# A change to a kernel

A Trainium2 kernel in raw Bass. Each change is traced through the code before it is run; then its result is given, and at the end why.

## The inputs

From the reference program:

~~~python
kernel_name = 'mk_flamingo_gated_d2_seqx_r8_944c7f'
~~~

The reference program's inputs, by name, type and shape:

~~~text
x: float32 [4, 256, 256]
ctx_2048: float32 [4, 256, 256]
mask_BxS2_ik0: int32 [4, 256]
g_xattn: float32 [2]
g_ffn: float32 [2]
L0_xattn_Wq: float32 [256, 256]
L0_xattn_bq: float32 [256]
L0_xattn_Wk: float32 [256, 256]
L0_xattn_bk: float32 [256]
L0_xattn_Wv: float32 [256, 256]
L0_xattn_bv: float32 [256]
L0_xattn_Wo: float32 [256, 256]
L0_xattn_bo: float32 [256]
L0_xattn_ln_gamma: float32 [256]
L0_xattn_ln_beta: float32 [256]
L0_xattn_residual_scale: float32 []
L0_ffn_W1: float32 [7, 256, 256]
L0_ffn_Wg: float32 [7, 256, 256]
L0_ffn_W2: float32 [7, 256, 256]
L0_ffn_Ws1: float32 [256, 256]
L0_ffn_Wsg: float32 [256, 256]
L0_ffn_Ws2: float32 [256, 256]
L0_ffn_gate_w: float32 [256, 7]
L0_ffn_gate_b: float32 [7]
L0_ffn_biases: float32 [7]
L1_xattn_Wi: float32 [768, 16]
L1_xattn_bi: float32 [16]
L1_xattn_Wf: float32 [768, 16]
L1_xattn_bf: float32 [16]
L1_xattn_ln_scale: float32 [256]
L1_ffn_w_gate: float32 [1024, 256]
L1_ffn_w_up: float32 [1024, 256]
L1_ffn_w_down: float32 [256, 1024]
~~~

## The kernel

This version passes the check below. Parts that the changes do not touch are left out, as marked.

~~~python
from contextlib import ExitStack
import numpy as np
import concourse.bass as bass
from concourse import mybir
P = 128
F32, F32R, BF16, U32, I32, F8 = (mybir.dt.float32, mybir.dt.float32r, mybir.dt.bfloat16, mybir.dt.uint32, mybir.dt.int32,
                                 mybir.dt.float8e4)
ALU = mybir.AluOpType
ACT = mybir.ActivationFunctionType
AX = mybir.AxisListType
K_TERM = (0, 0, 0, 1, 1, 1, 2, 2)
Q_TERM = (0, 1, 2, 0, 1, 2, 0, 1)
# ... lines 13 to 19 left out
    def add(self, instruction):
        instruction.then_inc(self.sem, 1)
        self.n += 1
        return self.n
    def wait(self, n=None):
        self.engine.wait_ge(self.sem, self.n if n is None else n)
TURNS = [("ctx", 0, 0), ("ctx", 0, 1), ("w", 0), ("w", 1), ("x", 0, 0), ("x", 0, 1), ("w", 2), ("w", 3),
         ("ctx", 1, 0), ("ctx", 1, 1), ("x", 1, 0), ("x", 1, 1)]
TURN_BANK = (0, 1, 2, 3, 0, 1, 4, 5, 4, 5, 4, 5)
# ... lines 29 to 54 left out
def step_order(NX):
    st = lambda name, *ix: [(name, i) for i in (ix or (0,))]
    plan = st("key_masks") + st("ln_in", 0) + st("ln_root", 0) + st("turn", 0, 1, 2) + st("bias_turn") + st("project", 0) + st("turn", 3)
# ... lines 58 to 74 left out
    plan += flat(first[:2]) + st("project", 3) + st("turn", 6, 7) + st("ln_in", 1) + st("ln_root", 1) + flat(first[2:]) + st("v_project", 0)
    plan += st("ln_out", 1) + flat(attention(1)) + st("v_project", 1) + st("tanh")
    plan += weave(attention(2), st("turn", 8, 9)) + weave(attention(3), st("turn", 10, 11))
    end = attention_end(3)
    plan += end[0] + end[1] + st("project", 4) + end[2] + st("project", 5) + end[3] + end[4] + st("project", 6) + end[5]
    plan += st("delta_in", 0) + st("delta_root", 0) + st("project", 7) + st("v_project", 2, 3) + st("score", 16, 17)
    plan += st("delta_mid", 0) + st("delta_out", 0) + st("score", 18, 19) + st("ln_in", 2) + st("score", 20, 21) + st("ln_root", 2)
    plan += st("ln_out", 2) + st("score", 22, 23) + st("clamp", 16, 17, 18, 19) + st("xt", 0) + st("route", 0) + st("x_split", 0)
    rest = [st("values", 4) + st("clamp", 20, 21) + st("values_copy", 4) + st("route_rank", 0), st("clamp", 22, 23) + st("route_weigh", 0)]
    def expert(k, mx=None):
        now = st("gate", 2 * k) + st("up", 2 * k)
        if SPLIT_FROM < k + 1 < 2 * NX:
            now += st("w_split", k + 1)
        if k:
            now += st("out", 2 * k - 2)
        if mx is not None and mx < 12:
            now += st("mx_quantise", mx)
        now += st("gate", 2 * k + 1)
        if mx is not None and mx < 12:
            now += st("mx_grids", mx)
        now += st("up", 2 * k + 1)
        if mx is not None and mx > 0:
            now += st("mx_turn", mx - 1)
        if k:
# ... lines 99 to 105 stand in the diff
    def cells(g, first=0):
        units = []
        for j in range(4):
            w = 4 * g + j
            u = st("cell_score", w)
            if w % 16 == 0:
                u = st("cell_exponent", w) + u
            if w % 16 < 15:
                u = u + st("cell_exponent", w + 1)
            if g > first:
                if j == 1:
                    u = st("cell_values", g - 1) + u + st("cell_values_copy", g - 1)
                if j == 3:
                    u = st("turn3", g - 1) + u + st("cell_normalise", g - 1)
            if g % 4 == 0:
                u = [[], st("turn_gates", g // 4), st("spread", g // 4), st("state", g // 2)][j] + u
            if g % 4 == 1 and j == 2:
                u = st("state", g // 2 + 1) + u
            units.append(u)
        return units
    def cells_end(g):
        return [st("cell_values", g) + st("cell_values_copy", g), st("turn3", g) + st("cell_normalise", g)]
    def prepare(n):
        return st("ln_in", 4 + n) + st("ln_root", 4 + n) + st("ln_out", 4 + n) + st("xt", 2 + n) + st("q_high", 2 * n, 2 * n + 1) \
# ... lines 130 to 136 stand in the diff
    plan += weave(expert(14, 11) + expert(15, 12), finish(0))
    plan += st("out", 30, 31) + st("quantise", 0) + st("accumulate", 30, 31)
    line = [(1, 0), (2, 1), (3, 2), (4, None), (5, 3), (6, 4), (7, 5), (8, 6), (9, 7)]
    def stage_d(j):
# ... lines 141 to 146 left out
        part = lambda hf: [] if tile is None else st("gate_up", 2 * tile + hf) + st("product", 2 * tile + hf)
        turn_early = j >= 2 and j - 2 < len(line) and line[j - 2] is not None and line[j - 2][1] is None
        early, late = (now("q_turn", 2), []) if turn_early else ([], now("q_turn", 2))
        return [now("last", 4, True) + early, part(0), part(1) + late, now("quantise", 0) + now("down", 3, True)]
    ready = prepare(1)
    plan += st("q_turn", 0) + ready[:3] + flat(stage_d(0)[:3]) + ready[3:] + flat(stage_d(0)[3:])
    plan += flat(stage_d(1) + stage_d(2)[:3])
    plan += weave(flat([cells(g, 4) for g in range(4, 8)]), [[]] + stage_d(2)[3:]) + flat(cells_end(7))
    plan += weave(finish(1), stage_d(3)[:3]) + flat(stage_d(3)[3:])
    plan += flat(flat([stage_d(j) for j in range(4, len(line) + 4)]))
    return plan
def flamingo_layers(nc, a, out):
    B, S, D = a["x"].shape
    NT = B * S // P
    KC = D // P
    H = 16
    HD = D // H
    HC = H // KC
    NE = a["L0_ffn_W1"].shape[0]
    TOP = 3
    NI = a["L1_ffn_w_gate"].shape[0]
    HALF = 512
    NH = B * S // HALF
    TH = HALF // P
    VS = HD + 1
    LN_EPS, CELL_EPS = 1e-5, 1e-6
    with ExitStack() as ctx_:
# ... lines 174 to 182 left out
        ctx = sb("ctx", [P, NT, D])
        ctxT = sb("ctxT", [P, KC, NT * P])
        xnT = sb("xnT", [P, KC, NT * P])
        tok = sb("tok", [P, NT, D])
# ... lines 187 to 197 left out
        vaug = sb("vaug", [P, NT, H * VS + 15])
        pvs = sb("pvs", [P, 2, 512])
        rsum = sb("rsum", [P, 2, 16])
# ... lines 201 to 209 left out
        mt = sb("mt", [P, 2, 512])
# ... lines 211 to 222 left out
        qstate = probs[:, :, 4:6, S:S + P]
# ... lines 224 to 227 left out
        arows = sb("arows", [P, 4, D])
        bv, bo, lng, lnb = (arows[:, q, :] for q in range(4))
        lsc = sb("lsc", [P, D])
# ... lines 231 to 242 left out
        wgi = sb("wgi", [P, 3, KC, 2, H])
        wgate = sb("wgate", [P, 4, 2, 32])
        bif = sb("bif", [P, 2])
        st = sb("st", [P, NT, 6])
# ... lines 247 to 254 left out
        cmp_ = sb("cmp_", [P, 2, TH, NE, NE])
        cw = sb("cw", [P, NT, NE + 1])
        gtmp = sb("gtmp", [P, 6, S])
# ... lines 258 to 264 stand in the diff
        wexpf = wexp[:, :, :, :, :].rearrange("p w j c d -> p (w j c d)")
        xqT = wexpf[:, 0:1024].bitcast(BF16).rearrange("p (c t) -> p c t", c=KC)
        inter = wexpf[:, 1024:3072].rearrange("p (r t) -> p r t", r=2)
# ... lines 268 to 272 left out
        NQ = NT + NH
        q_half = {0: 0, 4: 1}.get
        q_tile = lambda k: k - 1 if k < 4 else k - 2
        def q_source(k):
            if q_half(k) is None:
                return inter[:, q_tile(k) % 2, :]
            return tok[:, TH * q_half(k):TH * q_half(k) + TH, :].rearrange("p t d -> p (t d)")
        dexp_slot = lambda w: dexp[:, w % 2, :] if w < 16 or w % 4 < 2 else silu_sb[:, w % 2, :]
        probs_r = sb_rounded("probs_r", [P, 2, HC, 2 * S], "probs")
        tok_r = sb_rounded("tok_r", [P, NT, D], "tok")
        parts_r = sb_rounded("parts_r", [P, KC, HALF], "parts")
        xnT_r = sb_rounded("xnT_r", [P, KC, NT * P], "xnT")
        wexp_r = sb_rounded("wexp_r", [P, WR, 3, KC, D], "wexp")
# ... lines 286 to 289 left out
        bank = ctx_.enter_context(nc.psum_tensor("bank", [P, 8, 512], F32))
        part_dram = nc.dram_tensor("part_dram", (2, 4, 3, P, HALF), BF16, kind="Internal").ap()
        names = """ctx_loaded0 ctx_loaded1 x_loaded0 x_loaded1 qkb_loaded mask_loaded bv_loaded small_loaded late_loaded router_loaded gate_loaded
            idf_made idb_made vones_made consts_made gscaled tanh_done x_beta
# ... lines 294 to 296 left out
            scores_done exp_done clamp_done pv_done pv_copied t1_done ctx_normed t2_done t2_copied
            wo_done wo_biased
            logits_done logits_read rexp_in rexp_out a_done b_done w_high_ready w_low_ready x_high_ready x_low_ready sigmoid_done silu_ready h_ready o_done x2_acc
# ... lines 300 to 306 stand in the diff
        names += [f"{n}_loaded{i}" for n in ("wg", "w2") for i in range(WR)]
        names += [f"{n}_stacked{u}" for n in "kq" for u in range(4)]
        s = {n: sem(n) for n in names}
# ... lines 310 to 313 left out
        def stack_load(eng, dst, slot, which, unit, terms, signal):
            for g in range(8):
                src = part_dram[which, unit, terms[g]].rearrange("(j r) t -> r j t", r=16)
                eng.dma_start(dst[16 * g:16 * g + 16, slot, :, :], src).then_inc(signal, 16)
# ... lines 318 to 322 left out
        def score_probs(u):
            g, jj = u // 4, u % 4
            heads = probs[:, g % 2, :, :].rearrange("p (r a) t -> p a r t", a=2)
            return heads[:, jj % 2, 2 * (jj // 2):2 * (jj // 2) + 2, :]
        def group(g):
            return g // 4, g // 2 % 2, 2 * (g // 4) + g % 2, (g % 2) * S
        small_loads = [
# ... lines 330 to 332 left out
            (bo[:, :], a["L0_xattn_bo"].partition_broadcast(P)), (lsc[:, :], a["L1_xattn_ln_scale"].partition_broadcast(P)),
# ... lines 334 to 338 left out
        plan = step_order(NE + 1)
        ln_order = [i for name, i in plan if name == "ln_out"]
        project_order = [i for name, i in plan if name == "project"]
# ... lines 342 to 346 left out
        def _(sp):
            load_ctx = lambda n: sp.dma_start(ctx[:, 4 * n:4 * n + 4, :], ctx_dram[:, 4 * n:4 * n + 4, :]).then_inc(s[f"ctx_loaded{n}"], 16)
# ... lines 349 to 353 left out
            for dst, src in small_loads[:3]:
                sp.dma_start(dst, src, allow_slow_non_contiguous=True).then_inc(s["small_loaded"], 16)
            for dst, src in small_loads[3:]:
                sp.dma_start(dst, src, allow_slow_non_contiguous=True).then_inc(s["late_loaded"], 16)
# ... lines 358 to 364 left out
            def load_mx(i):
                if i < 8:
                    src = a["L1_ffn_w_" + ("gate" if i < 4 else "up")].rearrange("(r p) d -> p r d", p=P)[:, 2 * (i % 4):2 * (i % 4) + 2, :]
                    dst = mxraw[:, i % 2, :].rearrange("p (r d) -> p r d", r=2)
                else:
                    src = a["L1_ffn_w_down"].rearrange("(r p) o -> p r o", p=P)[:, (i - 8) // 2, 512 * (i % 2):512 * (i % 2) + 512]
                    dst = mxraw[:, i % 2, :]
                sp.dma_start(dst, src).then_inc(s[f"mx_loaded{i % 2}"], 16)
# ... lines 373 to 386 left out
            def mx_quantise(i):
# ... lines 388 to 390 left out
            def q_split(u):
                sp.wait_ge(s[f"q_split{u % 2}"], u // 2 + 1)
                store_parts(sp, 0, u, "cq_stored", u + 1)
                if u >= 2:
                    sp.wait_ge(s["qk_done"], 8 * (u - 1))
                stack_load(sp, qrep, u % 2, 0, u, Q_TERM, s[f"q_stacked{u}"])
            def ln_in(k):
# ... lines 398 to 402 left out
            def cell_values(g):
                if g in (1, 3):
                    sp.wait_ge(s["qk_done"], 4 * (g + 1))
# ... lines 406 to 411 left out
            steps = dict(up=up, out=out, mx_quantise=mx_quantise, q_split=q_split, ln_in=ln_in,
# ... lines 413 to 418 left out
        def _(gp):
# ... lines 420 to 429 left out
            gp.memset(vaug[:, :, :], 1.0).then_inc(s["vones_made"], 1)
# ... lines 431 to 434 left out
            def mx_quantise(i):
# ... lines 436 to 444 left out
            def quantise(k):
# ... lines 446 to 455 left out
            gp.tensor_scalar(lng[:, :], lng[:, :], tg[:, 0:1], 1.0, ALU.mult, ALU.mult).then_inc(s["gscaled"], 1)
            gp.tensor_scalar(lsc[:, :], lsc[:, :], tg[:, 1:2], 1.0, ALU.mult, ALU.mult).then_inc(s["gscaled"], 1)
# ... lines 458 to 486 left out
            for b in range(B):
                for j, nm in enumerate(("bi", "bf")):
                    gp.dma_start(bif[32 * b:32 * b + H, j:j + 1], a["L1_xattn_" + nm].rearrange("(h o) -> h o", o=1)).then_inc(s["gate_loaded"], 16)
            for j, nm in enumerate(("Wi", "Wf")):
                for r in range(3):
                    gp.dma_start(wgi[:, r, :, j, :], a["L1_xattn_" + nm][r * D:(r + 1) * D, :].rearrange("(c p) h -> p c h", p=P)).then_inc(s["gate_loaded"], 16)
            gp.wait_ge(s["evacuated"], len(TURNS))
            gp.wait_ge(s["a_done"], 2)
            for u in range(4):
# ... lines 496 to 499 left out
                seq.add(gp.tensor_tensor(rest, src, parts[:, u, 0, :], ALU.subtract))
# ... lines 501 to 503 left out
                gp.tensor_tensor(parts[:, u, 2, :], rest, parts[:, u, 1, :], ALU.subtract).then_inc(s["kl1"], 1)
                gp.wait_ge(s["kl1"], u + 1)
                gp.dma_start(part_dram[1, u].rearrange("a p t -> p a t"), parts[:, u, :, :]).then_inc(s["ck_stored"], 16)
            def x_split(n):
# ... lines 508 to 511 left out
                gp.tensor_tensor(x_low[n], xnT[:, :, HALF * n:HALF * n + HALF], x_high[n].bitcast(F32),
                                 ALU.subtract).then_inc(s["x_low_ready"], 1)
            x_split(0)
            gp.wait_ge(s["gate_loaded"], 16 * 14)
            seq.wait()
            for j in range(2):
                seq.add(gp.tensor_copy(wgate[:, 0:2, j, 0:H], wgi[:, 0, :, j, :]))
                seq.add(gp.tensor_tensor(wgate[:, 2:4, j, 0:H], wgi[:, 1, :, j, :], wgi[:, 2, :, j, :], ALU.add))
            seq.wait()
            seq.add(gp.memset(head_cols, 1.0 / float(np.sqrt(HD))))
            seq.wait()
            own = head_cols.rearrange("p (c h) -> p c h", c=KC)
            seq.add(gp.affine_select(out=own, in_=own, compare_op=ALU.is_ge, fill=0.0, base=0,
                                     pattern=[[0, KC], [-HD, HC]], channel_multiplier=1))
            seq.wait()
            seq.add(gp.affine_select(out=own, in_=own, compare_op=ALU.is_ge, fill=0.0, base=HD - 1,
                                     pattern=[[0, KC], [HD, HC]], channel_multiplier=-1))
            seq.wait()
            gp.memset(done_word[:, :], 0.0).then_inc(s["consts_made"], 1)
            gp.wait_ge(s["pv_done"], 8)
# ... lines 532 to 540 stand in the diff
                low = wexp_r[:, k % WR, 0:2, :, :].rearrange("p j c d -> p (j c d)").rearrange("p (q o) -> p q o", o=P)
                gp.tensor_tensor(low, raw, w_high[k % 2].bitcast(F32), ALU.subtract).then_inc(s["w_low_ready"], 1)
            def q_split(u):
# ... lines 544 to 547 left out
                seq.add(gp.tensor_tensor(mt1, xnT[:, c, HALF * n:HALF * n + HALF], parts[:, u, 0, :], ALU.subtract))
# ... lines 549 to 551 left out
                gp.tensor_tensor(parts[:, u, 2, :], mt1, parts[:, u, 1, :], ALU.subtract).then_inc(s["q_split1"], 1)
            def state(b):
                n = b // 2
                gp.wait_ge(s["ge_copied"], n + 1)
                if b >= 1:
# ... lines 557 to 569 stand in the diff
        @block.tensor
        def _(pe):
            read_by = {}
            def claim(b, reader, count):
                if b in read_by:
                    pe.wait_ge(*read_by[b])
                read_by[b] = (s[reader], count)
            def warm_up():
                pe.wait_ge(s["idb_made"], 1)
                for _ in range(8):
                    pe.matmul(bank[:, 6, :].rearrange("p (q t) -> p q t", q=4), identb[:, :],
                              identb[:, :].unsqueeze(1).broadcast_to([P, 4, P]), start=True, stop=True)
            def bias_turn(_):
                pe.wait_ge(s["qkb_loaded"], 32)
                claim(7, "bias_placed", 3)
                pe.transpose(bank[:, 7, 0:2 * KC], bias_rows, identf[0:2 * KC, 0:2 * KC]).then_inc(s["small_turned"], 1)
            def mask_turn(_):
                pe.wait_ge(s["mask_copied"], 1)
                claim(7, "mask_placed", 1)
                pe.transpose(bank[:, 7, 0:NT], mask_f, identf[0:NT, 0:NT]).then_inc(s["small_turned"], 1)
            def turn(f):
# ... lines 591 to 593 left out
                claim(TURN_BANK[f], "evacuated", f + 1)
                dst = bank[:, TURN_BANK[f], :]
                if kind == "ctx":
                    n, c = at
                    pe.wait_ge(s[f"ctx_loaded{n}"], 16)
                    blocks = [ctx[:, TH * n + q, P * c:P * c + P] for q in range(4)]
                elif kind == "x":
                    n, c = at
                    pe.wait_ge(s["normed"], normed_by(n))
                    blocks = [tok[:, TH * n + q, P * c:P * c + P] for q in range(4)]
# ... lines 604 to 610 left out
            def project(u):
                kind, n, c = u % 2, u // 4, u // 2 % 2
                src = xnT if kind else ctxT
                pe.wait_ge(s["evacuated"], turned_by(("w", kind), *((("ctx", "x")[kind], n, k) for k in range(KC))))
# ... lines 615 to 620 left out
            def v_project(w):
                pe.wait_ge(s["evacuated"], turned_by(("w", 2), ("ctx", w // 2, 0), ("ctx", w // 2, 1)))
# ... lines 623 to 644 left out
            def values(g):
                n, c, b, _ = group(g)
# ... lines 647 to 668 left out
            def turn2(g):
                n, c, b, _ = group(g)
# ... lines 671 to 749 left out
            def gate_rows(n):
                pe.wait_ge(s["xt_evacuated"], 4 + 2 * n + 2)
                pe.wait_ge(s["consts_made"], 1)
# ... lines 753 to 760 left out
            def turn_gates(n):
# ... lines 762 to 777 left out
            def state(b):
                pe.wait_ge(s["keys_ready"], b + 1)
# ... lines 780 to 785 left out
            def cell_exponent(w):
                g, j = w // 4, 2 * (w % 4)
                n, c, b, _ = group(g)
# ... lines 789 to 801 left out
                m.then_inc(s["e_done"], 1)
            def cell_score(w):
# ... lines 804 to 806 left out
                claim(bk, "c_done", w + 1)
# ... lines 808 to 810 left out
                for q in range(2):
                    for a in range(2):
                        at = slice(col + P * a, col + P * a + P)
                        m = pe.matmul(bank[:, bk, S * q + P * a:S * q + P * a + P], krep[:, slot, j + q, at], qrep[:, slot, j + q, at],
                                      start=True, stop=True)
                m.then_inc(s["qk_done"], 1)
            def cell_values(g):
                n, c, b, _ = group(g)
                pe.wait_ge(s["c_done"], 4 * (g + 1))
                pe.wait_ge(s["qstate_ready"], n + 1)
                pe.wait_ge(s["state_ready"], b + 1)
                if g == 0:
                    pe.wait_ge(s["ctx_v_placed"], NT)
                claim(6, "pvc_copied", g + 1)
                for half in range(2):
                    for kc in range(2):
                        at = S * half + P * kc
                        if kc == 1:
                            pe.matmul(bank[:, 6, at:at + P], state_sb(b)[:, 2 * c + half, :], qstate[:, c, b % 2, :],
                                      start=True, stop=False, skip_group_check=True)
                        for q in range(4):
                            j = 4 * half + q
                            h0 = (HC * c + j) * VS
                            m = pe.matmul(bank[32 * q:32 * q + 32, 6, at:at + P], vaug[:, 2 * b + kc, h0:h0 + 32],
                                          probs[:, g % 2, j, P * kc:P * kc + P], start=(kc == 0), stop=True, skip_group_check=True)
# ... lines 836 to 842 stand in the diff
                    pe.wait_ge(s["last_q_ready"], 1)
                else:
                    pe.wait_ge(s["q_ready"], k + 1)
# ... lines 846 to 850 left out
                claim(bk, reader, count)
# ... lines 852 to 856 left out
            def gate_up(y):
                i, hf = y // 2, y % 2
                pe.wait_ge(s["xqt_copied"], i // TH + 1)
                for r, wt, reader in ((0, wgT, "sil_done"), (1, wuT, "inter_ready")):
                    claim(2 * (y % 2) + r, reader, y + 1)
# ... lines 862 to 865 left out
            def down(i):
                pe.wait_ge(s["it_copied"], i + 1)
                claim(4 + i % 2, "x_final", i + 1)
                for k in range(8):
                    m = pe.matmul(bank[:, 4 + i % 2, 0:D], itT[:, i % 2, k, :], wdT[:, k, :], start=(k == 0), stop=(k == 7))
                m.then_inc(s["dn_done"], 1)
            warm_up()
            steps = dict(bias_turn=bias_turn, mask_turn=mask_turn, turn=turn, project=project, v_project=v_project, score=score, values=values, turn1=turn1, turn2=turn2,
                         wo=wo, xt=xt, route=route, gate=gate, up=up, out=out, mx_turn=mx_turn, gate_rows=gate_rows,
                         turn_gates=turn_gates, spread=spread, state=state, cell_exponent=cell_exponent, cell_score=cell_score,
                         cell_values=cell_values, turn3=turn3, q_turn=q_turn, gate_up=gate_up, down=down)
            for name, i in plan:
# ... lines 878 to 880 left out
        def _(act):
# ... lines 882 to 885 left out
            def turn(f):
                act.wait_ge(s["turned"], f + 1)
                kind, *at = TURNS[f]
                if kind == "w":
                    dst = wT[:, at[0], :, :].rearrange("p c d -> p (c d)")
                else:
                    n, c = at
                    dst = (ctxT if kind == "ctx" else xnT)[:, c, HALF * n:HALF * n + HALF]
                act.activation(dst, bank[:, TURN_BANK[f], :], ACT.Copy).then_inc(s["evacuated"], 1)
            def bias_turn(_):
                act.wait_ge(s["small_turned"], 1)
                act.wait_ge(s["kmask_made"], 2)
                for parity in range(2):
                    act.activation(bkm[:, parity, :], bank[:, 7, 0:KC], ACT.Copy, scale=kmask[:, parity:parity + 1]).then_inc(s["bias_placed"], 1)
                act.activation(bqk[:, :, :].rearrange("p j c -> p (j c)"), bank[:, 7, 0:2 * KC], ACT.Copy).then_inc(s["bias_placed"], 1)
            def project(u):
# ... lines 902 to 911 left out
                for parity in range(2):
                    act.activation(krows[:, parity, c, HALF * n:HALF * n + HALF], bank[:, PROJECT_BANK[u], :], ACT.Identity,
                                   bias=bkm[:, parity, c:c + 1], scale=kmask[:, parity:parity + 1]).then_inc(s[f"key_rows{c}"], 1)
# ... lines 915 to 917 left out
            def score(u):
# ... lines 919 to 925 left out
                act.activation(score_probs(u), bank[:, bk:bk + 2, :], ACT.Exp,
                               scale=1.0 / float(np.sqrt(HD))).then_inc(s["exp_done"], 1)
            def w_split(k):
# ... lines 929 to 935 left out
            def x_split(n):
# ... lines 937 to 939 left out
            def values_copy(g):
# ... lines 941 to 943 left out
                act.activation(pvs[:, g % 2, :], bank[:, 6, :], ACT.Copy).then_inc(s["pv_copied"], 1)
            def cell_values_copy(g):
                act.wait_ge(s["pvc_done"], g + 1)
                if g >= 2:
                    act.wait_ge(s["t3_done"], g - 1)
                act.activation(pvs[:, g % 2, :], bank[:, 6, :], ACT.Copy).then_inc(s["pvc_copied"], 1)
            def turn2_copy(g):
                n, c, b, _ = group(g)
                act.wait_ge(s["t2_done"], g + 1)
                act.activation(xnT[:, c, S * b:S * b + S], bank[:, 7, 0:S], ACT.Copy).then_inc(s["t2_copied"], 1)
# ... lines 954 to 961 left out
            def gate(w):
# ... lines 963 to 966 left out
                act.activation(silu_sb[:, w % 2, :], bank[:, 0, :], ACT.Silu if direct else ACT.Tanh, scale=1.0 if direct else 0.5).then_inc(s["sigmoid_done"], 1)
            def mx_turn(i):
                act.wait_ge(s["mx_turned"], i + 1)
                if i == 0:
                    act.wait_ge(s["ctx_v_placed"], NT)
                src = bank[:, 7, 0:256].bitcast(BF16)
                if i < 8:
                    dst = (wgT if i < 4 else wuT)[:, :, 256 * (i % 4):256 * (i % 4) + 256].rearrange("p c (r o) -> p r c o", r=2)
                    src = src.rearrange("p (r c o) -> p r c o", r=2, c=2)
                else:
                    r, half = (i - 8) // 2, i % 2
                    dst = wdT[:, 4 * half:4 * half + 4, P * r:P * r + P]
                    src = src.rearrange("p (k o) -> p k o", k=4)
                act.activation(dst, src, ACT.Copy).then_inc(s["mx_evac"], 1)
# ... lines 981 to 985 left out
            def gate_rows(n):
                r = slice(64 * n, 64 * n + 64)
                act.wait_ge(s["gate_z"], n + 1)
                k = seq.add(act.activation(gtmp[r, 5, :], gtmp[r, 5, :], ACT.Exp, scale=-1.0))
                seq.wait(k)
                act.activation(gtmp[r, 5, :], gtmp[r, 5, :], ACT.Ln, bias=1.0).then_inc(s["gate_abs"], 1)
            def gate_decay(n):
                r = slice(64 * n, 64 * n + 64)
                act.wait_ge(s["decay_in"], n + 1)
                act.activation(gtmp[r, 4, 0:P], gtmp[r, 1, 0:P], ACT.Exp, scale=-1.0, bias=gtmp[r, 0, P - 1:P]).then_inc(s["decay_out"], 1)
                act.activation(gtmp[r, 4, P:S], gtmp[r, 0, P:S], ACT.Exp, bias=last_max[r, :]).then_inc(s["decay_out"], 1)
                act.wait_ge(s["em_in"], n + 1)
                act.activation(gtmp[r, 5, :], gtmp[r, 2, :], ACT.Exp, scale=-1.0).then_inc(s["em_out"], 1)
            def turn_gates(n):
                act.wait_ge(s["ge_turned"], n + 1)
                act.activation(geT[:, n, :, :].rearrange("p q r -> p (q r)"), bank[:, 7, 0:192], ACT.Copy).then_inc(s["ge_copied"], 1)
            def cell_exponent(w):
                bk = cell_bank(w)[0]
                act.wait_ge(s["e_done"], w + 1)
# ... lines 1005 to 1014 stand in the diff
                if n is not None:
                    act.activation(xqT[:, :, HALF * n:HALF * n + HALF], bank[:, 6, :].bitcast(BF16).rearrange("p (c t) -> p c t", c=2),
                                   ACT.Copy).then_inc(s["xqt_copied"], 1)
# ... lines 1018 to 1023 left out
            def gate_up(y):
                act.wait_ge(s["gu_done"], y + 1)
                if y >= 2:
                    act.wait_ge(s["inter_ready"], y - 1)
                act.activation(sil2[:, y % 2, :], bank[:, 2 * (y % 2), :], ACT.Silu).then_inc(s["sil_done"], 1)
# ... lines 1029 to 1035 stand in the diff
        @block.vector
        def _(v):
            seq = Count(v, s["v_seq"])
            def inverse_root(y, w, u, g):
                seq.wait()
                seq.add(v.tensor_scalar(y.bitcast(I32), w.bitcast(I32), -0.5, float(ROOT_SEED), ALU.mult, ALU.add))
                seq.wait()
                seq.add(v.tensor_tensor(g, w, y, ALU.mult))
                seq.wait()
                seq.add(v.tensor_tensor(u, g, y, ALU.mult))
                seq.wait()
                seq.add(v.scalar_tensor_tensor(g, u, ROOT_C, g, ALU.subtract, ALU.mult))
                seq.add(v.scalar_tensor_tensor(y, u, ROOT_C, y, ALU.subtract, ALU.mult))
                seq.wait()
                seq.add(v.tensor_tensor(u, g, y, ALU.mult))
                seq.wait()
                seq.add(v.scalar_tensor_tensor(g, u, 10.0 / (3.0 * ROOT_K ** 2), u, ALU.subtract, ALU.mult))
                seq.add(v.tensor_scalar(y, y, -0.375 * ROOT_K ** 5, None, ALU.mult))
                seq.wait()
                seq.add(v.scalar_tensor_tensor(y, g, 5.0 / ROOT_K ** 4, y, ALU.add, ALU.mult))
            def ln_in(k):
# ... lines 1057 to 1069 left out
            def ln_root(k):
                inverse_root(ri[:, k, :], ve[:, k, :], ru[:, 0, :], ru[:, 1, :])
            def ln_out(k):
# ... lines 1073 to 1094 left out
            def key_masks(_):
                v.wait_ge(s["idf_made"], 1)
                strips = identf[:, :].rearrange("p (r a d) -> p a r d", a=2, d=HD)
                for parity in range(2):
                    v.tensor_reduce(kmask[:, parity:parity + 1], strips[:, parity, :, :], AX.XY, ALU.add).then_inc(s["kmask_made"], 1)
# ... lines 1100 to 1125 left out
            def clamp(u):
                g, jj = u // 4, u % 4
                _, _, b, _ = group(g)
# ... lines 1129 to 1133 left out
            def normalise(g):
                n, c, b, _ = group(g)
# ... lines 1136 to 1141 left out
                dst = tok[:, 2 * b:2 * b + 2, P * c:P * c + P].rearrange("p t (h v) -> p t h v", v=HD)
# ... lines 1143 to 1145 left out
            def wo(w):
# ... lines 1147 to 1149 left out
                v.tensor_tensor(tok[:, 2 * w:2 * w + 2, :], bank[:, 4 + w % 2, :].rearrange("p (t d) -> p t d", t=2),
                                bo[:, :].unsqueeze(1).broadcast_to([P, 2, D]), ALU.add).then_inc(s["wo_biased"], 1)
# ... lines 1152 to 1165 left out
            def delta_mid(n):
                i0 = TH * n
                seq.wait()
                v.wait_ge(s["gscaled"], 2)
# ... lines 1170 to 1178 left out
            def route(n):
# ... lines 1180 to 1183 left out
                v.tensor_tensor(lgt, bank[:, XT_BANK[n], 0:8 * TH].rearrange("p (t e) -> p t e", e=8)[:, :, 0:NE],
                                gb[:, :].unsqueeze(1).broadcast_to([P, TH, NE]), ALU.add).then_inc(s["logits_read"], 1)
# ... lines 1186 to 1188 left out
                v.tensor_tensor(lg[:, 0, :, :], lgt, bc(lgs[:, 0, :]), ALU.subtract).then_inc(s["rexp_in"], 1)
# ... lines 1190 to 1257 left out
            def mx_quantise(i):
# ... lines 1259 to 1268 left out
            def mx_grids(i):
# ... lines 1270 to 1276 left out
            def q_split(u):
# ... lines 1278 to 1285 left out
                v.tensor_tensor(parts[:, u, 2, :], mt2, parts[:, u, 1, :], ALU.subtract).then_inc(s["q_split0"], 1)
# ... lines 1287 to 1295 left out
            def gate_scan(n):
# ... lines 1297 to 1306 left out
                v.tensor_scalar(last_max[r, :], gtmp[r, 0, P - 1:P], -1.0, None, ALU.mult).then_inc(s["decay_in"], 1)
                v.tensor_tensor(row(2), row(3), row(0), ALU.subtract).then_inc(s["em_in"], 1)
            def gate_split(n):
# ... lines 1310 to 1314 left out
                seq.add(v.tensor_tensor(rest, both, npart[r, 0, :], ALU.subtract))
# ... lines 1316 to 1318 left out
                seq.add(v.tensor_tensor(npart[r, 2, :], rest, npart[r, 1, :], ALU.subtract))
# ... lines 1320 to 1324 left out
            def spread(n):
                v.wait_ge(s["decay_spread"], n + 1)
                if n == 1:
                    v.wait_ge(s["pvc_done"], 4)
                queries = xnT[:, :, HALF * n:HALF * n + HALF].rearrange("p c (b t) -> p c b t", b=2)[:, :, :, P:S]
                v.tensor_tensor(qstate, queries, bank[:, 6:8, 0:S].rearrange("p b (c t) -> p c b t", c=KC),
                                ALU.mult).then_inc(s["qstate_ready"], 1)
            def state(b):
                v.wait_ge(s["state_done"], b + 1)
                if b >= 2:
                    v.wait_ge(s["pvc_done"], 4)
                blocks = bank[:, 7, 0:H * VS].rearrange("p (r h v) -> p r h v", r=4, v=VS)
                own = head_cols.rearrange("p (r h) -> p r h", r=4).unsqueeze(3).broadcast_to([P, 4, 4, VS])
                v.tensor_tensor(state_sb(b).rearrange("p r (h v) -> p r h v", v=32)[:, :, :, 0:VS], blocks, own, ALU.mult).then_inc(s["state_ready"], 1)
            def cell_score(w):
                g, j = w // 4, 2 * (w % 4)
                v.wait_ge(s["qk_done"], w + 1)
                v.wait_ge(s["d_done"], w + 1)
                if w == 0:
                    v.wait_ge(s["pv_done"], 8)
                if g >= 2 and j == 0:
                    v.wait_ge(s["pvc_done"], g - 1)
# ... lines 1347 to 1393 stand in the diff
                if q_half(k) is not None:
                    v.wait_ge(s["normed"], normed_by(6 + q_half(k)))
                else:
# ... lines 1397 to 1421 left out
            def last(i):
                v.wait_ge(s["dn_done"], i + 1)
                v.scalar_tensor_tensor(x[:, i, :], bank[:, 4 + i % 2, 0:D], tg[:, 3:4], x[:, i, :], ALU.mult, ALU.add).then_inc(s["x_final"], 1)
            steps = dict(key_masks=key_masks, mask_turn=mask_turn, ln_in=ln_in, ln_root=ln_root, ln_out=ln_out, project=project,
                         v_project=v_project, tanh=tanh, clamp=clamp, normalise=normalise, wo=wo, delta_in=delta_in, delta_root=delta_root,
# ... lines 1427 to 1433 stand in the diff
                    steps[name](i)
_INS = ['x', 'ctx_2048', 'mask_BxS2_ik0', 'g_xattn', 'g_ffn', 'L0_xattn_Wq', 'L0_xattn_bq', 'L0_xattn_Wk', 'L0_xattn_bk',
        'L0_xattn_Wv', 'L0_xattn_bv', 'L0_xattn_Wo', 'L0_xattn_bo', 'L0_xattn_ln_gamma', 'L0_xattn_ln_beta',
# ... lines 1437 to 1453 left out
~~~

## The check

Each version is built for the chip and then run in the instruction-level simulator with its race detector on. The run must end, and the outputs must be finite and agree with the reference within bounds. A version can fail by a data race, a semaphore race, a deadlock, NaN or inf, wrong values, a read of memory that it has not written, or a refusal by the build. The simulator fills memory that was never written with NaN and refuses most reads of bytes that still belong to an earlier tile.

## Change 1, to the kernel above

~~~diff
--- before.py
+++ after.py
@@ -99,7 +99,7 @@
             now += st("accumulate", 2 * k - 2) + st("out", 2 * k - 1)
         return now + (st("accumulate", 2 * k - 1) if k else [])
     plan += weave(flat([expert(k) for k in range(3)]), rest + attention(6, 4) + attention(7, 4) + attention_end(7))
-    plan += st("w_split", 3)
+    plan += st("centre") + st("w_split", 3)
     chain = st("delta_in", 1) + st("delta_root", 1) + st("delta_mid", 1) + st("delta_out", 1) + st("ln_in", 3) + st("ln_root", 3) + st("ln_out", 3)
     plan += weave(expert(3, 0) + expert(4, 1) + expert(5, 2), chain)
     plan += weave(expert(6, 3), st("xt", 1) + st("route", 1)) + st("x_split", 1) + weave(expert(7, 4), st("route_rank", 1) + st("route_weigh", 1))
@@ -130,7 +130,7 @@
             + st("gate_rows", n) + st("q_split", 2 * n) + st("gate_scan", n) + st("q_split", 2 * n + 1) + st("gate_split", n) \
             + st("gate_decay", n) + st("gate_place", n)
     def finish(n):
-        return st("cell_in", n) + st("cell_mid", n) + st("cell_out", n) + st("ln_in", 6 + n) + st("ln_root", 6 + n) + st("ln_out", 6 + n)
+        return st("cell_mid", n) + st("cell_out", n) + st("ln_in", 6 + n) + st("ln_root", 6 + n) + st("ln_out", 6 + n)
     first = prepare(0)
     plan += expert(8, 5) + weave(expert(9, 6), first[:3] + [[]] + first[3:5]) + weave(expert(10, 7), first[5:])
     plan += weave(expert(11, 8) + expert(12, 9) + expert(13, 10), flat([cells(g) for g in range(4)]) + cells_end(3))
@@ -258,7 +258,8 @@
         npart = pvs[:, :, :].rearrange("p a t -> p (a t)").bitcast(BF16)[:, 0:6 * S].rearrange("p (q t) -> p q t", q=3)
         kdecay = cmp_[:, :, :, :, :].rearrange("p a t e f -> p (a t e f)")[:, 0:D]
         head_rows = arows[:, 3, :].rearrange("p (c t) -> p c t", c=KC)
-        head_cols, last_max = wgi[:, 0, 0, 0, :], wgi[:, 1, 0, 0, 0:1]
+        head_cols, last_max = wgi[:, 0, 0, 0, :], wgi[:, 0, 0, 1, 0:1]
+        means = wgi[:, 1:3, :, :, :].rearrange("p r c j h -> p (r c j h)").rearrange("p (i h) -> p i h", h=H)
         mb = sb("mb", [96, B, 2 * S], BF16)
         geT = sb("geT", [P, NH, 3, 64])
         hstat = arows[:, :, :].rearrange("p a t -> p (a t)")[:, 0:6 * NH * 64].rearrange("p (q n h) -> p q n h", q=6, n=NH)
@@ -300,7 +301,7 @@
             mx_quant mx_turned mx_evac kl1 qh1 q_split0 q_split1 ctx_v_placed
             gates_done gate_z gate_abs em_in em_out ge_turned ge_copied mb_ready
             decay_in decay_out decay_spread qstate_ready keys_ready state_done state_ready
-            e_done d_done qk_done c_done pvc_done pvc_copied t3_done h_placed h_centred h_squared h_scaled
+            e_done d_done qk_done c_done pvc_done pvc_copied t3_done h_read h_squared h_summed means_made
             mx_scaled q_rounded q_ready last_q_ready q_turned xqt_copied gu_done sil_done inter_ready it_copied dn_done x_final out_stored
             v_seq a_seq g_seq""".split()
         names += [f"w_loaded{i}" for i in range(4)] + [f"mx_loaded{i}" for i in range(2)]
@@ -532,9 +533,11 @@
             for b in range(2):
                 seq.add(gp.memset(state_sb(b), 0.0))
             seq.wait()
+            mean_of = lambda i: means[:, i, :].unsqueeze(2).broadcast_to([P, H, HD])
+            gp.wait_ge(s["means_made"], 1)
             for i in range(NT):
-                gp.tensor_scalar(vaug[:, i, 0:H * VS].rearrange("p (h v) -> p h v", v=VS)[:, :, 0:HD],
-                                 ctx[:, i, :].rearrange("p (h v) -> p h v", v=HD), 1.0, 1.0, ALU.mult, ALU.mult).then_inc(s["ctx_v_placed"], 1)
+                gp.tensor_tensor(vaug[:, i, 0:H * VS].rearrange("p (h v) -> p h v", v=VS)[:, :, 0:HD],
+                                 ctx[:, i, :].rearrange("p (h v) -> p h v", v=HD), mean_of(i), ALU.subtract).then_inc(s["ctx_v_placed"], 1)
             def w_split(k):
                 gp.wait_ge(s["w_high_ready"], k - SPLIT_FROM + 1)
                 raw = wexp[:, k % WR, 0:2, :, :].rearrange("p j c d -> p (j c d)").rearrange("p (q o) -> p q o", o=P)
@@ -557,13 +560,11 @@
                     gp.wait_ge(s["state_done"], b)
                 keys = vaug[:, 2 * b, 0:H * VS].rearrange("p (h v) -> p h v", v=VS)[:, :, 0:HD]
                 decay = geT[:, n, 2, 32 * (b % 2):32 * (b % 2) + H]
-                gp.tensor_tensor(kdecay.rearrange("p (h d) -> p h d", d=HD), keys, decay.unsqueeze(2).broadcast_to([P, H, HD]),
-                                 ALU.mult).then_inc(s["keys_ready"], 1)
-            def cell_in(n):
-                gp.wait_ge(s["h_centred"], n + 1)
-                gp.tensor_tensor(pvs[:, :, :].rearrange("p a (u d) -> p (a u) d", d=D), tok[:, TH * n:TH * n + TH, :],
-                                 lsc[:, :].unsqueeze(1).broadcast_to([P, TH, D]), ALU.mult).then_inc(s["h_scaled"], 1)
-            steps = dict(w_split=w_split, x_split=x_split, mx_grids=mx_quantise, q_split=q_split, state=state, cell_in=cell_in, quantise=quantise)
+                heads = kdecay.rearrange("p (h d) -> p h d", d=HD)
+                seq.add(gp.tensor_tensor(heads, keys, mean_of(2 * b), ALU.add))
+                seq.wait()
+                gp.tensor_tensor(heads, heads, decay.unsqueeze(2).broadcast_to([P, H, HD]), ALU.mult).then_inc(s["keys_ready"], 1)
+            steps = dict(w_split=w_split, x_split=x_split, mx_grids=mx_quantise, q_split=q_split, state=state, quantise=quantise)
             for name, i in plan:
                 if name in steps and (name, i) != ("x_split", 0):
                     steps[name](i)
@@ -836,7 +837,7 @@
                 m.then_inc(s["pvc_done"], 1)
             def turn3(g):
                 pe.wait_ge(s["pvc_copied"], g + 1)
-                claim(7, "h_placed", g + 1)
+                claim(7, "h_squared", g + 1)
                 turn_heads(pvs[:, g % 2, :], s["t3_done"])
             def q_turn(k):
                 if k == NQ - 1:
@@ -1005,10 +1006,12 @@
                 if w >= 2:
                     act.wait_ge(s["c_done"], w - 1 if w < 20 else w - 3)
                 act.activation(dexp_slot(w), bank[:, bk, :], ACT.Exp).then_inc(s["d_done"], 1)
-            def cell_in(n):
-                act.wait_ge(s["h_centred"], n + 1)
-                act.activation(mt[:, :, :].rearrange("p a t -> p (a t)"), tok[:, TH * n:TH * n + TH, :].rearrange("p t d -> p (t d)"),
-                               ACT.Square).then_inc(s["h_squared"], 1)
+            def cell_normalise(g):
+                act.wait_ge(s["h_read"], g + 1)
+                if g >= 2:
+                    act.wait_ge(s["h_summed"], g - 1)
+                act.activation(mt[:, g % 2, 0:S].rearrange("p (t h v) -> p t h v", t=2, v=HD),
+                               bank[:, 7, :].rearrange("p (t h v) -> p t h v", t=2, v=32)[:, :, :, 0:HD], ACT.Square).then_inc(s["h_squared"], 1)
             def q_turn(k):
                 act.wait_ge(s["q_turned"], k + 1)
                 n = q_half(k)
@@ -1029,7 +1032,7 @@
             steps = dict(turn=turn, project=project, tanh=tanh, score=score, values_copy=values_copy, turn2_copy=turn2_copy,
                          bias_turn=bias_turn, cell_values_copy=cell_values_copy, w_split=w_split, x_split=x_split, xt=xt, route=route,
                          gate=gate, mx_turn=mx_turn, q_high=q_high, gate_rows=gate_rows, gate_decay=gate_decay,
-                         turn_gates=turn_gates, cell_exponent=cell_exponent, cell_in=cell_in, q_turn=q_turn, gate_up=gate_up)
+                         turn_gates=turn_gates, cell_exponent=cell_exponent, cell_normalise=cell_normalise, q_turn=q_turn, gate_up=gate_up)
             for name, i in plan:
                 if name in steps:
                     steps[name](i)
@@ -1347,47 +1350,55 @@
                 pair = lambda ap: ap.rearrange("p (q t) -> p q t", q=2)
                 v.scalar_tensor_tensor(probs[:, g % 2, j:j + 2, 0:S], pair(bank[:, cell_bank(w)[1], :]), 1.0 / float(np.sqrt(HD)),
                                        pair(dexp_slot(w)), ALU.mult, ALU.mult).then_inc(s["c_done"], 1)
+            def centre(_):
+                for n in range(NH):
+                    v.wait_ge(s[f"ctx_loaded{n}"], 16)
+                v.wait_ge(s["consts_made"], 1)
+                seq.add(v.tensor_reduce(means, ctx[:, :, :].rearrange("p i (h v) -> p i h v", v=HD), AX.X, ALU.add))
+                seq.wait()
+                v.tensor_scalar(means, means, 1.0 / HD, None, ALU.mult).then_inc(s["means_made"], 1)
             def cell_normalise(g):
                 n, c, b, _ = group(g)
                 v.wait_ge(s["t3_done"], g + 1)
                 v.wait_ge(s["ge_copied"], n + 1)
                 v.wait_ge(s["xt_turned"], 4 + 2 * n + 2)
+                if g == 0:
+                    v.wait_ge(s["gscaled"], 3)
                 t = bank[:, 7, :].rearrange("p (t h v) -> p t h v", t=2, v=32)
                 row = 32 * (b % 2) + HC * c
                 r2 = lambda q: rsum[:, q, :].rearrange("p (t h) -> p t h", t=2)
+                of_group = lambda q: hstat[:, q, n, :].rearrange("p (t h) -> p t h", h=H)[:, 2 * (b % 2):2 * (b % 2) + 2, HC * c:HC * c + HC]
                 seq.add(v.scalar_tensor_tensor(r2(0), t[:, :, :, HD], -1.0, geT[:, n, 0:2, row:row + HC], ALU.mult, ALU.max))
-                seq.wait()
-                seq.add(v.tensor_tensor(r2(0), t[:, :, :, HD], r2(0), ALU.max))
-                seq.wait()
+                dst = tok[:, 2 * b:2 * b + 2, P * c:P * c + P].rearrange("p t (h v) -> p t h v", v=HD)
+                seq.add(v.tensor_tensor(dst, t[:, :, :, 0:HD], lsc[:, P * c:P * c + P].rearrange("p (h v) -> p h v", v=HD).unsqueeze(1)
+                                        .broadcast_to([P, 2, HC, HD]), ALU.mult))
+                seq.wait()
+                v.tensor_tensor(r2(0), t[:, :, :, HD], r2(0), ALU.max).then_inc(s["h_read"], 1)
+                v.wait_ge(s["h_read"], g + 1)
                 seq.add(v.tensor_scalar(r2(0), r2(0), CELL_EPS, None, ALU.add))
                 seq.wait()
-                seq.add(v.reciprocal(rsum[:, 1, :], rsum[:, 0, :]))
-                seq.wait()
-                dst = tok[:, 2 * b:2 * b + 2, P * c:P * c + P].rearrange("p t (h v) -> p t h v", v=HD)
-                v.tensor_tensor(dst, t[:, :, :, 0:HD], r2(1).unsqueeze(3).broadcast_to([P, 2, HC, HD]), ALU.mult).then_inc(s["h_placed"], 1)
-            def cell_in(n):
-                v.wait_ge(s["h_placed"], 4 * (n + 1))
+                seq.add(v.reciprocal(of_group(1), r2(0)))
+                v.wait_ge(s["h_squared"], g + 1)
+                v.tensor_reduce(of_group(0), mt[:, g % 2, 0:S].rearrange("p (t h v) -> p t h v", t=2, v=HD), AX.X, ALU.add).then_inc(s["h_summed"], 1)
+            def cell_mid(n):
+                squares, scale, var, root, u, g = (hstat[:, q, n, :] for q in range(6))
+                v.wait_ge(s["h_summed"], 4 * (n + 1))
+                seq.wait()
+                seq.add(v.scalar_tensor_tensor(var, squares, 1.0 / HD, scale, ALU.mult, ALU.mult))
+                seq.wait()
+                seq.add(v.tensor_tensor(var, var, scale, ALU.mult))
+                seq.wait()
+                seq.add(v.tensor_scalar(var, var, CELL_EPS, None, ALU.add))
+                inverse_root(root, var, u, g)
+                seq.wait()
+                seq.add(v.tensor_tensor(root, root, scale, ALU.mult))
+            def cell_out(n):
+                seq.wait()
                 h3 = tok[:, TH * n:TH * n + TH, :].rearrange("p t (h v) -> p (t h) v", v=HD)
-                seq.add(v.tensor_reduce(hstat[:, 0, n, :], h3, AX.X, ALU.add))
-                seq.wait()
-                seq.add(v.tensor_scalar(hstat[:, 1, n, :], hstat[:, 0, n, :], 1.0 / HD, None, ALU.mult))
-                seq.wait()
-                v.tensor_tensor(h3, h3, hstat[:, 1, n, :].unsqueeze(2).broadcast_to([P, 64, HD]), ALU.subtract).then_inc(s["h_centred"], 1)
-            def cell_mid(n):
-                v.wait_ge(s["h_squared"], n + 1)
-                seq.add(v.tensor_reduce(hstat[:, 2, n, :], mt[:, :, :].rearrange("p a (h v) -> p (a h) v", v=HD), AX.X, ALU.add))
-                seq.wait()
-                seq.add(v.tensor_scalar(hstat[:, 3, n, :], hstat[:, 2, n, :], 1.0 / HD, CELL_EPS, ALU.mult, ALU.add))
-                inverse_root(hstat[:, 4, n, :], hstat[:, 3, n, :], hstat[:, 5, n, :], hstat[:, 0, n, :])
-            def cell_out(n):
-                v.wait_ge(s["h_scaled"], n + 1)
-                seq.wait()
-                flat_h = pvs[:, :, :].rearrange("p a t -> p (a t)")
-                h3 = flat_h.rearrange("p (h v) -> p h v", v=HD)
-                xh = x[:, TH * n:TH * n + TH, :].rearrange("p t d -> p (t d)")
-                seq.add(v.tensor_tensor(h3, h3, hstat[:, 4, n, :].unsqueeze(2).broadcast_to([P, 64, HD]), ALU.mult))
-                seq.wait()
-                seq.add(v.tensor_tensor(xh, xh, flat_h, ALU.add))
+                half = lambda a: a[:, TH * n:TH * n + TH, :].rearrange("p t d -> p (t d)")
+                seq.add(v.tensor_tensor(h3, h3, hstat[:, 3, n, :].unsqueeze(2).broadcast_to([P, 64, HD]), ALU.mult))
+                seq.wait()
+                seq.add(v.tensor_tensor(half(x), half(x), half(tok), ALU.add))
                 seq.wait()
             def quantise(k):
                 src, b = q_source(k), k % 2
@@ -1427,7 +1438,7 @@
                          delta_mid=delta_mid, delta_out=delta_out, route=route, route_rank=route_rank, route_weigh=route_weigh, up=up, accumulate=accumulate, mx_quantise=mx_quantise, mx_grids=mx_grids,
                          q_split=q_split, gate_rows=gate_rows, gate_scan=gate_scan, gate_split=gate_split,
                          gate_place=gate_place, spread=spread, state=state, cell_score=cell_score,
-                         cell_normalise=cell_normalise, cell_in=cell_in, cell_mid=cell_mid, cell_out=cell_out,
+                         centre=centre, cell_normalise=cell_normalise, cell_mid=cell_mid, cell_out=cell_out,
                          quantise=quantise, product=product, last=last)
             for name, i in plan:
                 if name in steps:
~~~

### Trace

1. The diff, hunk by hunk.
- `step_order`: a `centre` step goes before `w_split` 3. `cell_in` leaves `finish(n)`.
- Views: `last_max` moves to `wgi[:, 0, 0, 1, 0:1]`. New `means` is `wgi[:, 1:3]` viewed as [P, i, 16].
- Semaphores: `h_placed`, `h_centred`, `h_scaled` become `h_read`, `h_summed`, `means_made`.
- GpSimd prelude: waits `means_made`, then `vaug` = `ctx` minus the head mean.
- GpSimd `state`: the mean is added back into `kdecay`, then decay is multiplied. `cell_in` is removed.
- PE `turn3`: bank 7 is claimed with reader `h_squared`.
- ScalarE: `cell_in` becomes `cell_normalise(g)`, squaring bank 7 into `mt[:, g % 2, 0:S]`.
- VectorE: `centre` is new; `cell_normalise`, `cell_mid`, `cell_out` are rewritten over `tok`, `rsum`, `hstat`, `mt`.
- The three `steps` dictionaries follow.

2. Shapes of `means`. `vaug[:, :, :]`, `wgi` and `hstat` fix H = 16, KC = 2, and `for i in range(NT)` with two halves of TH = 4 gives NT = 8. `wgi[:, 1:3]` holds 2·2·2·16 = 128 words, which is 8·16. `mean_of(i)` is [P, 16, 16] by broadcast, equal to the `ctx` and `vaug` views with HD = 16. The reduce reads [P, 8, 16, 16] along X and writes [P, 8, 16]. `head_cols` takes words 0–15 of the first row and `last_max` word 16, so the three views are disjoint.

3. Does `centre` overwrite gate weights still in use? GpSimd reads `wgi[:, 1]` and `wgi[:, 2]` into `wgate` with `seq.add`, then executes `seq.wait()` before the memset that increments `consts_made`. VectorE waits `consts_made` ≥ 1 before the reduce. The loads themselves are covered by `gate_loaded` ≥ 16·14 (8 small plus 6 large). `last_max` is written by `gate_scan`, later on the same VectorE queue. Closed by the `consts_made` wait.

4. Is `ctx` intact at `centre`? Both `ctx_loaded` semaphores are awaited at 16. ScalarE's first `mx_turn` waits `ctx_v_placed` ≥ NT, apparently because its destination shares those bytes. GpSimd places values only after `means_made`, whose instruction follows a `seq.wait()` on the reduce. The new reader therefore finishes before that overwrite.

5. Can the pair `means_made` and `consts_made` deadlock? GpSimd reaches `consts_made` before its wait `pv_done` ≥ 8, needing among others turns, `a_done` and `x_split` 0, all earlier in the plan. Then it waits `pv_done` ≥ 8 (values 0 to 7, also before `centre`) and `means_made`. `centre` precedes `w_split` 3, apparently the first plan step served by the later GpSimd loop apart from the excluded `x_split` 0; experts 0–2 are called without `mx`. No cycle appears.

6. Arithmetic of centring. The output is linear in the values, so centred `vaug` columns make each head's output mean zero, while column HD remains 1.0 and keeps the denominator. Keys come from `vaug` too: `heads = keys + mean_of(2 * b)` restores `ctx` up to rounding. `seq.wait()` separates that add from the in-place multiply, satisfying the Trainium skill's warning that consecutive Pool instructions are not a barrier. Reuse of `kdecay` is guarded by `state_done` ≥ b.

7. Normalisation. `scale` = 1/(max + eps), `var` = squares/16 · scale · scale + eps, `root` is multiplied by `scale`, and `tok` already holds h·`lsc`. So `hstat[:, 3]` times `tok` is the wanted product; index 3 is `root` in the unpacking order. `of_group` for g = 3 (n 0, c 1, b 1) addresses tiles 2–3 and heads 8–15; `cell_out` flattens as t·16 + h, which agrees. For g = 7 (n 1, c 1, b 3) it picks the same places in n = 1.

8. `hstat` shares rows 0–2 of `arows`. The earlier writes are now to q = 0 and 1, words 0–255, row `bv`. Its layer-0 use is in value projection, long before. `lng` is rows q = 4, 5, written only in `cell_mid`. `head_rows` is row 3, outside the 768 words.

9. Bank 7. VectorE reads it twice with `seq.add`, waits both, then reads a third time with `h_read`. ScalarE waits `h_read` ≥ g + 1 before reading, so the two engines never overlap there. PE's next use of the bank waits `h_squared` ≥ g + 1. This is the ordering the skill's PSUM page demands per bank and quadrant. At most one input of each VectorE instruction is PSUM, and the operands are [P, 2, 8, 16] throughout.

10. `mt` is now written during the cell loop. Could GpSimd still be using it for `q_split(1)` when ScalarE writes at g = 0? Scores of g = 0 plausibly use only unit 0, so the score path need not cover unit 1. But `cell_values(0)` waits `state_ready` ≥ 1, which comes through PE from `keys_ready`, incremented by GpSimd's `state(0)` issued after `q_split(1)`. Each Q7 core works in FIFO order and completion needs all eight, so the older read is done. For g = 4, `state(2)` follows `q_split(3)` the same way. Unit 0 on VectorE is behind `t3_done` and `h_read`.

11. Slot reuse of `mt`: g = 2 waits `h_summed` ≥ 1, g = 7 waits ≥ 6. VectorE reduces only after `h_squared` ≥ g + 1. The guard of GpSimd's `q_split(3)` is left out; the reduces of g 0–3 precede `ln_in` 5, whose result those splits consume. Whether the MX steps use `mt` is in left-out lines.

12. VectorE hazards. `r2(0)` is waited between maximum, add and reciprocal. The next group's first write of `r2(0)` follows the reciprocal's read on the same queue, likely ordered by a wait in the steps between. `reciprocal(of_group(1))` is waited by `seq.wait()` in `cell_mid`, the sums by `h_summed` ≥ 4(n + 1). `cell_out` begins with `seq.wait()` covering `root`.

13. The same-step exchange `h_read` → `h_squared` → `h_summed` runs at one plan position on both engines, so it cannot cycle.

14. `lsc` is now read by VectorE, with `gscaled` ≥ 3 at g = 0. Only two increments are printed, for `lng` and `lsc`. Would the wait hang? `delta_mid` waits 2 although it has no evident use for `lsc`; that fits a first increment in the left-out lines, making `lng` second and `lsc` third. The deciding line is not printed, so this remains a modest risk.

15. Removing `cell_in` drops its `pvs` use. `gate_split(1)` then overwrites `pvs` through `npart` after VectorE has passed `t3_done` ≥ 4 in `cell_normalise(3)`, so PE's last read is ordered.

16. Weighing. No printed line fails. The riskiest new access is ScalarE's write of `mt` inside the cell loop, closed by `pe.wait_ge(s["state_ready"], b + 1)` together with GpSimd order. The residual doubt is a third `gscaled` increment, whose absence would be a hang. A pass is forecast.

Verdict before the run: it passes the check (chance of passing: 82 in 100).

### Result

The version deadlocked.

~~~text
DeadlockException: Deadlock detected!
simulate(): machine quiescent with 15 timeline(s) still parked — deadlock:
  Core 0: DVE is stuck at I-4711 (TensorScalarPtr, kernel.py:1371): gscaled (Sem115) is 2 and must be >= 3. Everything found on this core that adds to it has run; PL I-286 (TensorScalarPtr, kernel.py:458) is the last in program order.
  Core 0: PL is stuck at I-535 (TensorTensor, kernel.py:545): w_high_ready
~~~

## Trying a fix

Step 14 names this fault: `cell_normalise` waits for `gscaled` at 3, yet the message has it at 2, with PL I-286 the last increment. By count, line 458 is the printed `lsc` scaling, likely the second, so 2 supplies the order needed.

~~~diff
--- before.py
+++ after.py
@@ -1364,5 +1364,5 @@
                 v.wait_ge(s["xt_turned"], 4 + 2 * n + 2)
                 if g == 0:
-                    v.wait_ge(s["gscaled"], 3)
+                    v.wait_ge(s["gscaled"], 2)
                 t = bank[:, 7, :].rearrange("p (t h v) -> p t h v", t=2, v=32)
                 row = 32 * (b % 2) + HC * c
~~~

The count 2 is reached, as the message shows, and it still follows the `lsc` scaling before VectorE reads `lsc`. GpSimd should resume once the plan advances, since its `w_high_ready` wait looks downstream. No space or semaphore is added. The rewritten `cell_mid`, `cell_out` and later groups have not yet been run, so a fault in `mt` reuse or in the values could still show; the printed orderings speak against it. Chance of passing: 86 in 100.

The patched version passed the check.

The run confirms that a threshold of 2 ends the deadlock; the patched version was not run on a chip. The patch cures the fault and gives up no overlap and no part of the change. It orders nothing new: `delta_mid` 0 stands earlier in the plan and already makes VectorE wait for `gscaled` at 2, so deleting the new wait would likely serve too (not run). The passing run tested all hunks together and proves none alone.

## Why change 1 failed

A wait for at least a count is met only if the increments add up to that count. The rule comes from the meaning of `wait_ge`, and the run's message shows that the increments end one short.

Before the change, the printed reader of the scaled `lsc` in the cell path was GpSimd's `cell_in`, on the same queue as the scaling. VectorE's new read does need an order across engines, and `v.wait_ge(s["gscaled"], 2)` in `delta_mid` had already given it earlier on that queue.

A chip would hang too (not run): the debugging page of the Trainium skill lists an unsatisfiable semaphore wait as a cause of kernel hangs.

The trace in hindsight. Step 14 went wrong. It found the line, counted "Only two increments are printed, for `lng` and `lsc`", and then supposed a third in unprinted code. Its ground was that `delta_mid` waits 2 although it has "no evident use for `lsc`".

That reading was not checked against a simpler one: the older wait asks for the whole pair. No hunk of the change adds an increment of `gscaled`, yet the new wait asks for one more. Step 16's "No printed line fails" is false, since the new wait is printed and cannot be met; it kept the missing increment as a "residual doubt" and ranked it below a pass. The patched version passed with only that threshold lowered.

Step 9's "throughout" is too wide, though harmless: the operands built from `t[:, :, :, HD]` and `r2(0)` are [P, 2, 8].

Step 5's claim of no cycle through `means_made` and `consts_made` holds in that run.

To carry over. When a change adds a wait on an existing semaphore, add up the increments that the code shows and compare the new threshold with them and with the older waits. A threshold above the sum of all the increments that can run is never met. Where lines are left out, the older waits only hint at that sum.
